# A change to a kernel

A Trainium2 kernel in raw Bass. Each change is traced through the code before it is run; then its result is given, and at the end why.

## The inputs

From the reference program:

~~~python
kernel_name = 'mk_xattn_ffn_d1_seqx_r8_f8f17d'
~~~

The reference program's inputs, by name, type and shape:

~~~text
x: float32 [2, 256, 256]
ctx_512: float32 [2, 512, 64]
L0_xattn_Wq: float32 [2048, 256]
L0_xattn_w_kc_q: float32 [16, 128, 192]
L0_xattn_w_kc_kv: float32 [16, 128, 64]
L0_xattn_W_qr: float32 [16, 192, 64]
L0_xattn_W_kr: float32 [16, 64, 64]
L0_xattn_Wo: float32 [256, 2048]
L0_ffn_gate_weight: float32 [32, 256]
L0_ffn_e_score_correction_bias: float32 [32]
L0_ffn_w1: float32 [32, 128, 256]
L0_ffn_w3: float32 [32, 128, 256]
L0_ffn_w2: float32 [32, 256, 128]
L0_ffn_ws1: float32 [128, 256]
L0_ffn_ws3: float32 [128, 256]
L0_ffn_ws2: float32 [256, 128]
~~~

## The kernel

This version passes the check below. Parts that the changes do not touch are left out, as marked.

~~~python
from contextlib import ExitStack
import numpy as np
import concourse.bass as bass
from concourse import mybir
ALU = mybir.AluOpType
ACT = mybir.ActivationFunctionType
AX = mybir.AxisListType
F32 = mybir.dt.float32
F32R = mybir.dt.float32r
U32 = mybir.dt.uint32
P = 128
B, S, D = 2, 256, 256
L, DC = 512, 64
H, K, R, CQ = 16, 128, 64, 192
T = B * S
TT = T // P
ND = D // P
LC = L // P
HALF = CQ // 2
E, G, GE, TOPG, TOPK, I = 32, 4, 8, 2, 4, 128
SCALE = 2.5
EPS = 1e-5
HG = 4
NG = H // HG
NPG = HG // 2
NP = H // 2
NQT = 3
TAIL = 2 * HALF - P
REST = HALF - TAIL
WM = HG * (D + CQ)
WG = NPG * NQT * P + NPG * P
WN = HG * (DC + D)
WGRP = WM + WG + WN
TILES = H * B * (S // P)
TPG = TILES // NG
WE = 2 * ND * I + D
NX = E + 1
BLK = 64
NU = E
DIR = 12
NG_U = NU - DIR
XG, XS, YS, GS = 4, 4, 4, 4
NK = TT * TOPK
C_LT, C_ONE, C_IOTA, C_PAD, C_VAL, C_TS, C_TI, C_END = 0, P, P + E, P + E + BLK, P + 2 * E + BLK, P + 2 * E + BLK + NK, \
    P + 3 * E + BLK + NK, P + 4 * E + BLK + NK
C_OV, C_END = C_END, C_END + E
SPL_M = 3
GRPS = TILES // 4
QR, PR = 3, 4
LOOK, ALAG, CLAG = 2, 5, 7
PACE = 3
BY_V = (1, 3)
def build(nc, x, ctx_kv, w_attn, w_gate, gate_bias, w_exp, rope_q, rope_kv, ident_in, iota_in, w_sh, moe_c, iota_t, xn_dram, y_dram, out):
    with ExitStack() as stack:
        def sb(name, shape, dt=F32):
            return stack.enter_context(nc.sbuf_tensor(name, shape, dt))
        def sem(name):
            return stack.enter_context(nc.semaphore(name))
        x_sb = sb("x_sb", [P, TT, D])
        xn = sb("xn", [P, TT, D])
        xnT = sb("xnT", [P, 2, ND, T], F32R)
        nmat = sb("nmat", [P, NP, D])
        rope = sb("rope", [P, NQT, 2, S])
        rtmp = sb("rtmp", [P, 4, T])
        kdup = sb("kdup", [P, 2, B * L], F32R)
        prob = sb("prob", [P, 3, L])
        pT = sb("pT", [P, PR, LC, S])
        ctmp = sb("ctmp", [P, 2, S])
        ctT = sb("ctT", [P, NP, T])
# ... lines 70 to 104 left out
        found = sb("found", [P, E])
        idx = sb("idx", [P, 2, NU], U32)
        eo = sb("eo", [P, E], U32)
        place = sb("place", [P, 2, NK], U32)
        placef = sb("placef", [P, 3, NK])
        wsum = sb("wsum", [P, TT, 3])
        wslot = sb("wslot", [P, DIR])
        tokf = sb("tokf", [P, DIR])
        shift = sb("shift", [P, TT, 1])
        stage = sb("stage", [P, NU])
        epsc = sb("epsc", [P, 1])
        warm = sb("warm", [P, 2])
        early = ExitStack()
        def sb_early(name, shape, dt=F32):
            return early.enter_context(nc.sbuf_tensor(name, shape, dt))
# ... lines 120 to 127 left out
        bank = [stack.enter_context(nc.psum_tensor(f"bank{i}", [P, 512], F32)) for i in range(8)]
# ... lines 129 to 144 left out
        cnt_ps = bank[7][0:E, 0:E]
        inv_ps = bank[7][0:BLK, 0:2 * NU]
        xt_ps = bank[3]
        hu_ps = bank[0:2]
        gt_ps = bank[6]
        acc_ps = (bank[4], bank[7])
        sw_ps = bank[7][0:BLK, D:D + 2 * DIR]
        yu_ps = (bank[2], bank[5])
        def half_of(g):
            return (g % 2) * WGRP
        def wq(g, i, dc):
            a = half_of(g) + i * (D + CQ) + dc * P
            return wring[:, a:a + P]
        def wkcq(g, i):
            a = half_of(g) + i * (D + CQ) + D
            return wring[:, a:a + CQ]
        def wqrT(g, j, k):
            a = half_of(g) + WM + (j * NQT + k) * P
            return wring[:, a:a + P]
        def wkrT(g, j):
            a = half_of(g) + WM + NPG * NQT * P + j * P
            return wring[:, a:a + P]
        def wkv(g, i):
            a = half_of(g) + WM + WG + i * DC
            return wring[:, a:a + DC]
        def woT(g, i):
            a = half_of(g) + WM + WG + HG * DC + i * D
            return wring[:, a:a + D]
        m_v = msplit[:, 0:2 * ND * NPG * NQT * P].rearrange("p (s d j k n) -> p s d j k n", s=2, d=ND, j=NPG, k=NQT)
        moe = kvtab[:, :, :, :].rearrange("p n a c -> p (n a c)")
        rt_flat = rtmp[:, :, :].rearrange("p a t -> p (a t)")
        w_shared = rt_flat[:, 0:WE]
        xT_f = kvr[:, :, :, :].rearrange("p n a c -> p (n a c)").rearrange("p (d t) -> p d t", d=ND)
        xraw_T = pT[:, :, :, :].rearrange("p r c s -> p (r c s)")[:, 0:ND * T].rearrange("p (d t) -> p d t", d=ND)
        lgT = masked[:, :, :].rearrange("p t e -> p (t e)")
        eq_v = prob[:, 0, :]
        sh_s, sh_g = prob[:, 1, :], prob[:, 2, :]
        ct_flat = ctT[:, :, :].rearrange("p n t -> p (n t)")
        ones = xnT[:, :, :, :].rearrange("p a d t -> p (a d t)")
        one_ov, one_st = ones[:, 0:T], ones[:, T:2 * T]
        one_both = ones[:, 0:2 * T].rearrange("p (s i e) -> p s i e", s=2, e=E)
        one_r = ones[:, 2 * T:4 * T].rearrange("p (i r) -> p i r", r=BLK)
        sel_a, sel_b, em_a = ct_flat[:, 4 * T:5 * T], ct_flat[:, 5 * T:6 * T], ct_flat[:, 6 * T:6 * T + T // 2]
        xg = rope[:, :, :, :].rearrange("p k a s -> p (k a) s")
        xTu = nmat[:, 0:XS, :].rearrange("p r (d q) -> p r d q", d=ND)
        yu = nmat[:, XS:XS + YS, :]
        kv_flat = kv[:, :, :].rearrange("p n c -> p (n c)")
        su = kv_flat[:, 0:2 * I].rearrange("p (r n) -> p r n", r=2)
        gu = kv_flat[:, 2 * I:4 * I].rearrange("p (r n) -> p r n", r=2)
        gTu = ctmp[:, :, :].rearrange("p a s -> p (a s)")[:, 0:GS * P].rearrange("p (r n) -> p r n", r=GS)
        one_hot = kdup[:, :, :].rearrange("p a t -> p (a t)").rearrange("p (r i t) -> p r i t", r=2, i=2)
        yd = xnT[:, :, :, :].rearrange("p a d t -> p (a d t)").rearrange("p (r i a d) -> p r i a d", r=2, i=2, a=2)
        tokens = rt_flat[:, 2 * T:3 * T]
        w_both = ct_flat[:, 6 * T:6 * T + 2 * NK * DIR].rearrange("p (s i e) -> p s i e", s=2, e=DIR)
        w_ov, w_st = w_both[:, 0, :, :], w_both[:, 1, :, :]
        y4 = ctT[:, :, :].rearrange("p n t -> p (n t)").rearrange("p (t k d) -> p t k d", t=TT, k=TOPK)
        iota_over = moe[:, C_OV:C_END]
        lower, ones_e, iota_b = moe[:, C_LT:C_ONE], moe[:, C_ONE:C_IOTA], moe[:, C_IOTA:C_PAD]
        pad_row, val_row = moe[:, C_PAD:C_VAL], moe[:, C_VAL:C_TS]
        tri_s, tri_i = moe[0:E, C_TS:C_TI], moe[0:E, C_TI:C_OV]
        probs = [prob[:, 0, :], prob[:, 1, :], prob[:, 2, :], xn[:, 0:2, :].rearrange("p t d -> p (t d)")]
        wide = xn[:, 2:4, :].rearrange("p t (s m) -> p t s m", s=2)
        def f(ap):
            return ap.bitcast(F32)
        d_x = sem("d_x"); d_kv = sem("d_kv"); d_const = sem("d_const"); d_rope = sem("d_rope"); d_gate = sem("d_gate")
        d_wm = [[sem(f"d_wm{i}_{j}") for j in range(HG)] for i in range(2)]
        d_wg = [sem(f"d_wg{i}") for i in range(2)]
        d_wn = [sem(f"d_wn{i}") for i in range(2)]
        d_ws = sem("d_ws")
        d_sh = sem("d_sh"); d_moe = sem("d_moe"); d_xn = [sem(f"d_xn{i}") for i in range(TT)]
        d_xg = [sem(f"d_xg{i}") for i in range(XG)]; d_yu = [sem(f"d_yu{i}") for i in range(YS // 2)]
        d_y4 = [sem(f"d_y4{i}") for i in range(TT * TOPK)]
        d_out = sem("d_out")
# ... lines 218 to 220 left out
        kv_roped = sem("kv_roped")
        xT_mm = sem("xT_mm"); xT_hi = sem("xT_hi"); xT_lo = sem("xT_lo")
        kT_mm = sem("kT_mm"); kT_hi = sem("kT_hi"); kT_lo = sem("kT_lo")
        wk_full = sem("wk_full"); wk_out = sem("wk_out"); m_lo = sem("m_lo")
        rope_a = sem("rope_a"); rope_p = sem("rope_p")
        q_lo = sem("q_lo")
        s_mm = sem("s_mm"); s_max = sem("s_max"); s_exp = sem("s_exp"); s_inv = sem("s_inv")
        t_mm = sem("t_mm"); t_out = sem("t_out"); t_outv = sem("t_outv")
        r_mm = sem("r_mm"); s_wide = sem("s_wide"); pv_mm = sem("pv_mm"); c_half = sem("c_half"); c_sum = sem("c_sum")
        o_mm = sem("o_mm"); x1_done = sem("x1_done"); x1_stat = sem("x1_stat"); x2_std = sem("x2_std"); x2_mv = sem("x2_mv"); x2_n = sem("x2_n")
        y_mm = sem("y_mm"); y_fa = sem("y_fa"); n_mm = sem("n_mm"); n_ev = sem("n_ev"); rs_done = sem("rs_done"); lg_n = sem("lg_n")
        gs_mm = sem("gs_mm"); gate_c = sem("gate_c")
        lgT_mm = sem("lgT_mm"); lgT_ev = sem("lgT_ev"); lg_mm = sem("lg_mm"); lg_sc = sem("lg_sc")
        sh1_mm = sem("sh1_mm"); sh3_mm = sem("sh3_mm"); sh_silu = sem("sh_silu"); sh_gated = sem("sh_gated")
        sh_mm = sem("sh_mm"); sh_sum = sem("sh_sum")
        em_done = sem("em_done"); cnt_mm = sem("cnt_mm"); rank_mm = sem("rank_mm"); ov_done = sem("ov_done")
        base_mm = sem("base_mm"); cmp_done = sem("cmp_done"); eo_mm = sem("eo_mm"); eo_done = sem("eo_done")
        st_done = sem("st_done"); ov_one = sem("ov_one"); r_done = sem("r_done")
        inv_mm = sem("inv_mm"); idx_done = sem("idx_done")
        placed = sem("placed")
        xt_mm = sem("xt_mm"); xt_ev = sem("xt_ev"); hu_mm = sem("hu_mm"); su_done = sem("su_done"); gu_done = sem("gu_done")
        gt_mm = sem("gt_mm"); gt_ev = sem("gt_ev"); yu_mm = sem("yu_mm"); yu_ev = sem("yu_ev")
        fill_in = sem("fill_in"); q_own = sem("q_own"); q_swap = sem("q_swap")
        d_iota = sem("d_iota"); w_one = sem("w_one"); sw_mm = sem("sw_mm"); sw_done = sem("sw_done")
        oh_done = sem("oh_done"); yd_hi = sem("yd_hi"); acc_mm = sem("acc_mm")
        fin = sem("fin")
        PLAN = [
            {2: "M0", 3: "M1", 4: "-P0 -P1 -P2 A0", 5: "-N0 -N1", 6: "B0", 7: "C0 G0", 8: "M2 M3", 9: "A1 G1", 10: "B1 R0 R1 R2", 11: "C1", 13: "N0", 15: "P0 P1 P2"},
            {0: "-N1", 3: "M0 M1", 6: "A0 B0 M2", 7: "G0 M3 C0", 9: "z0 A1 B1", 10: "R0 R1 R2", 11: "C1", 12: "G1", 14: "P0 P1", 15: "P2 N0"},
            {1: "-N1", 2: "M0", 3: "M1", 6: "A0 B0", 7: "M2 C0", 8: "G0 M3", 10: "A1 B1", 11: "R0 R1 R2 C1", 13: "N0", 14: "G1", 15: "N1"},
            {0: "-P0 -P1 -P2", 2: "O0 O1 O2 O3", 8: "O4", 11: "S0", 15: "O5 O6"},
        ]
        def steps(t):
            g = t // TPG
            for s in PLAN[g].get(t % TPG, "").split():
                yield (g, s[1], int(s[2])) if s[0] == "-" else (g + 1, s[0], int(s[1]))
        PROLOGUE = [(0, s[0], int(s[1])) for s in "W6 M0 W2 X0 M1 W3 A0 B0 x0 G0 C0 M2 W5 z0 M3 R0 K0 R1 R2 A1 B1 C1 G1".split()]
        SEQ = PROLOGUE + [s for t in range(TILES) for s in steps(t)]
        USED = [s for s in SEQ if s[1] in "MGABCN" or (s[1] in "RP" and s[2] == NQT - 1)]
        USE = {s: u for u, s in enumerate(USED)}
        BY_DVE = [(NPG * g + i, "xyz".index(kind)) for g, kind, i in SEQ if kind in "xyz"]
        BY_POOL = [(p, k) for p in range(NP) for k in range(NQT) if (p, k) not in BY_DVE]
        TURNED = [s for s in USED if s[1] in "ABC"]
        def use(g, kind, i):
            return USE[g, kind, i]
        N_DONE = [max(use(g, kind, i) for kind, i in (("N", 1), ("M", HG - 1), ("G", 1))) + 1 for g in range(NG)]
        Q_DONE = [[max(use(g, kind, j) for kind in "ABC") + 1 for j in range(NPG)] for g in range(NG)]
        def await_out(eng, t):
            n, r = divmod(t, 4)
            k = len([i for i in range(r + 1) if i in BY_V])
            if r + 1 > k or n:
                eng.wait_ge(t_out, (4 - len(BY_V)) * n + r + 1 - k)
            if k or (n and BY_V):
                eng.wait_ge(t_outv, len(BY_V) * n + k)
        def m_parts(u, i):
            src = work[u % 2][:, 0:ND * CQ].rearrange("p (d a n) -> p d a n", d=ND, a=2)
            j = i // 2
            hd = i % 2
            own = [m_v[:, s, :, j, hd, :].rearrange("p d (a n) -> p d a n", a=2) for s in range(2)]
            rest = [m_v[:, s, :, j, 2, :].rearrange("p d (a i n) -> p d a i n", a=2, i=2)[:, :, :, hd, :] for s in range(2)]
            return [(own[0], own[1], src[:, :, :, 0:TAIL]), (rest[0], rest[1], src[:, :, :, TAIL:HALF])]
        block = stack.enter_context(nc.Block())
        def rope_tile(eng, link, g, j, k, scratch):
            if g >= 1:
                eng.wait_ge(wk_full, use(g - 1, "RP"[j], 2) + 1)
            own, other = abuf[:, j, k, :], abuf[:, j, NQT + k, :]
            cos = rope[:, k, 0, :].unsqueeze(1).to_broadcast([P, B, S])
            sin = rope[:, k, 1, :].unsqueeze(1).to_broadcast([P, B, S])
            t0, t1 = rtmp[:, scratch, :], rtmp[:, scratch + 1, :]
            eng.tensor_tensor(t0.rearrange("p (b s) -> p b s", b=B), own.rearrange("p (b s) -> p b s", b=B), cos, ALU.mult)
            link(eng.tensor_tensor(t1.rearrange("p (b s) -> p b s", b=B), other.rearrange("p (b s) -> p b s", b=B), sin,
                                   ALU.mult))
            return eng.tensor_tensor(roped[:, j, k, :], t0, t1, ALU.add)
        def await_roped(eng, p, k):
            if (p, k) in BY_DVE:
                eng.wait_ge(rope_a, BY_DVE.index((p, k)) + 1)
            else:
                eng.wait_ge(rope_p, BY_POOL.index((p, k)) + 1)
        def await_ropes(eng):
            eng.wait_ge(rope_p, len(BY_POOL))
            if BY_DVE:
                eng.wait_ge(rope_a, len(BY_DVE))
        @block.sync
        def _(sp):
            sp.dma_start(x_sb[:, :, :], x).then_inc(d_x, 16)
            def load_group(g, part):
                if part[0] == "m":
                    a, n, s = int(part[1]) * (D + CQ), D + CQ, d_wm[g % 2][int(part[1])]
                else:
                    a, n, s = {"g": (WM, WG, d_wg[g % 2]), "n": (WM + WG, WN, d_wn[g % 2])}[part]
                sp.dma_start(wring[:, half_of(g) + a:half_of(g) + a + n], w_attn[g, :, a:a + n]).then_inc(s, 16)
# ... lines 312 to 316 left out
            sp.dma_start(kvtab[:, :, :, :], rope_kv).then_inc(d_kv, 16)
            sp.dma_start(rope[:, :, :, :], rope_q).then_inc(d_rope, 16)
            load_group(0, "g")
            load_group(0, "n")
# ... lines 321 to 331 left out
            def load_expert(e):
                sp.dma_start(wall[:, e * WE:(e + 1) * WE], w_exp[e]).then_inc(d_ws, 16)
            held = 0
            for n, end in enumerate((WGRP, 2 * WGRP, 2 * WGRP + SPL_M * 2 * WE, 2 * WGRP + SPL_M * 2 * WE + 4 * NQT * T)):
                if n == 0:
                    sp.wait_ge(wk_full, N_DONE[NG - 2])
                elif n == 1:
                    sp.wait_ge(wk_full, N_DONE[NG - 1])
                elif n == 2:
                    sp.wait_ge(wk_full, max(*Q_DONE[NG - 1], N_DONE[NG - 1]))
                else:
# ... lines 343 to 359 left out
            for j in range(NG_U // 2):
                sp.wait_ge(yu_ev, j + 1)
                r = 2 * j % YS
                sp.dma_start(y_dram[2 * j * P:(2 * j + 2) * P, :].rearrange("(r p) d -> p r d", r=2), yu[:, r:r + 2, :]) \
                  .then_inc(d_yu[j % (YS // 2)], 16)
            for tt in range(TT):
                sp.wait_ge(fin, tt + 1)
# ... lines 367 to 369 left out
        def _(pe):
            def split3(out_ap, a_hi, a_lo, b_hi, b_lo, first, last):
                pe.matmul(out_ap, a_hi, b_hi, start=first, stop=False)
                pe.matmul(out_ap, a_hi, b_lo, start=False, stop=False)
                return pe.matmul(out_ap, a_lo, b_hi, start=False, stop=last)
            def fill(n):
                for _ in range(n):
                    pe.matmul(pv_ps[:, 0:S], prob[:, 0, 0:P], prob[:, 0, 0:S], start=True, stop=True)
            def bank_free(u):
                if u >= 2:
                    g, kind, i = USED[u - 2]
                    if kind == "M":
                        pe.wait_ge(m_lo, HG * g + i + 1)
                    elif kind in "RP":
                        pe.wait_ge(q_lo, NPG * g + "RP".index(kind) + 1)
                    else:
                        pe.wait_ge(wk_out, u - 1)
                        if kind in "ABC":
                            pe.wait_ge(q_swap, TURNED.index((g, kind, i)) + 1)
            def step(g, kind, i):
# ... lines 390 to 418 left out
                elif kind in "RP":
# ... lines 420 to 428 left out
                    else:
                        pe.matmul(work[u % 2][:, :], gmat[:, j, i, :], roped[:, j, i, :],
                                  start=False, stop=True, skip_group_check=True).then_inc(wk_full, 1)
                elif kind == "W":
                    fill(i)
# ... lines 434 to 446 left out
                elif kind == "O":
                    pe.wait_ge(wk_out, len(USED))
                    pe.wait_ge(q_lo, NP)
                    pe.wait_ge(c_sum, 2 * i + 2)
# ... lines 451 to 456 left out
                elif kind == "S":
                    for tt in range(TT):
                        pe.matmul(o_ps[tt // 2][:, (tt % 2) * D:(tt % 2 + 1) * D], ident[:, :], x_sb[:, tt, :],
                                  start=False, stop=False, skip_group_check=True)
            def scores(t):
                n, hh, st = t // 4, (t // 2) % 2, t % 2
                p, b = divmod(n, 2)
                pe.wait_ge(q_lo, p + 1)
                if t == 0:
                    pe.wait_ge(kT_lo, 2)
                if t >= 3:
                    pe.wait_ge(s_exp, t - 2)
                q = qsp[:, p % QR, hh, b * S + st * P:b * S + (st + 1) * P]
                pe.matmul(s_ps[t % 3][:, :], q, kdup[:, 0, b * L:(b + 1) * L], start=True, stop=False)
                pe.matmul(s_ps[t % 3][:, :], q, kdup[:, 1, b * L:(b + 1) * L], start=False, stop=True) \
                  .then_inc(s_mm, 1)
            def transposes(t):
                pe.wait_ge(s_exp, t + 1)
                if t >= 2:
                    await_out(pe, t - 2)
                for lc in range(LC):
                    mm = pe.transpose(t_ps[t % 2][:, lc * P:(lc + 1) * P], probs[t % 4][:, lc * P:(lc + 1) * P],
                                      ident[:, :])
                mm.then_inc(t_mm, 1)
            def quotients(n):
                pe.wait_ge(s_wide, n + 1)
                for st in range(2):
                    mm = pe.transpose(pv_ps[:, S + st * P:S + (st + 1) * P], wide[:, n % 2, st, :], ident[:, :])
                mm.then_inc(r_mm, 1)
            def attend(n):
                b = n % 2
                await_out(pe, 4 * n + 3)
                if n >= 1:
                    pe.wait_ge(c_sum, n)
                for lc in range(LC):
                    for hh in range(2):
                        mm = pe.matmul(pv_ps[hh * DC:(hh + 1) * DC, 0:S], kvr[:, b * LC + lc, 0, :],
                                       pT[:, (2 * n + hh) % PR, lc, :], start=(lc == 0), stop=(lc == LC - 1))
                        if lc == LC - 1:
                            mm.then_inc(pv_mm, 1)
# ... lines 497 to 502 left out
            for t in range(TILES):
# ... lines 504 to 506 left out
                n, late = divmod(t - ALAG, 4)
                if late == 0 and n >= 0:
                    attend(n)
                if late == 1 and n >= 0:
                    quotients(n)
                for s in steps(t):
# ... lines 513 to 526 left out
            def rows_T(k, bank_of, rows, signal):
                for tt in range(2 * k, 2 * k + 2):
                    for dc in range(ND):
                        mm = pe.transpose(bank_of[k][:, (dc * 2 + tt % 2) * P:(dc * 2 + tt % 2 + 1) * P],
                                          rows[:, tt, dc * P:(dc + 1) * P], ident[:, :])
                mm.then_inc(signal, 1)
            def keep_busy(n):
                for _ in range(n):
                    pe.matmul(bank[0][:, :], kdup[:, 0, 0:P], kdup[:, 0, 0:L], start=True, stop=True)
            def logits_T(k):
                for dc in range(ND):
                    for tt in range(2 * k, 2 * k + 2):
                        mm = pe.matmul(lgT_ps[tt * E:(tt + 1) * E, :], gateT[:, dc, :], xraw_T[:, dc, tt * P:(tt + 1) * P],
                                       start=(dc == 0), stop=(dc == ND - 1))
                mm.then_inc(lgT_mm, 1)
            def slot_weights():
                pe.wait_ge(w_one, 2)
                for k in range(NK):
                    mm = pe.matmul(sw_ps, f(one_r[:, k, :]), w_both[:, :, k, :], start=(k == 0), stop=(k == NK - 1))
                mm.then_inc(sw_mm, 1)
            def combine(p):
                pe.wait_ge(yu_ev, NG_U // 2 + p + 1)
                pe.wait_ge(oh_done, p + 1)
                for i in range(2):
                    for hl in range(2):
                        for tt in range(TT):
                            mm = pe.matmul(acc_ps[tt // 2][:, (tt % 2) * D:(tt % 2 + 1) * D],
                                           one_hot[:, p % 2, i, tt * P:(tt + 1) * P], yd[:, p % 2, i, hl, :],
                                           start=(p == 0 and i == 0 and hl == 0 and tt % 2 == 0),
                                           stop=(p == DIR // 2 - 1 and i == 1 and hl == 1 and tt % 2 == 1), skip_group_check=True)
                mm.then_inc(acc_mm, 1)
            def x_rows(j):
                if j >= 1:
                    pe.wait_ge(xt_ev, j)
                for u in (2 * j, 2 * j + 1):
                    pe.wait_ge(d_xg[u % XG], 16 * (u // XG + 1))
                    for dc in range(ND):
                        mm = pe.transpose(xt_ps[:, (u % 2 * ND + dc) * P:(u % 2 * ND + dc + 1) * P],
                                          xg[:, u % XG, dc * P:(dc + 1) * P], ident[:, :])
                mm.then_inc(xt_mm, 1)
            def hidden(j):
                pe.wait_ge(xt_ev, j + 1)
                if j >= 2:
                    pe.wait_ge(gu_done, j - 1)
                for u in (2 * j, 2 * j + 1):
                    for dc in range(ND):
                        for s, w in enumerate((over_w[u], u * WE)):
                            mm = pe.matmul(hu_ps[j % 2][s * BLK:(s + 1) * BLK, (u % 2) * 2 * I:(u % 2 + 1) * 2 * I],
                                           xTu[:, u % XS, dc, s * BLK:(s + 1) * BLK],
                                           wall[:, bass.ds(w + dc * 2 * I, 2 * I)], start=(dc == 0), stop=(dc == ND - 1))
                mm.then_inc(hu_mm, 1)
            def g_rows(j):
                pe.wait_ge(gu_done, j + 1)
                if j >= 1:
                    pe.wait_ge(gt_ev, j)
                for i in range(2):
                    mm = pe.transpose(gt_ps[:, i * P:(i + 1) * P], gu[:, i, :], ident[:, :])
                mm.then_inc(gt_mm, 1)
            def out_rows(j):
                pe.wait_ge(gt_ev, j + 1)
                if j == 0:
                    pe.wait_ge(sh_sum, TT)
                if j >= 2:
                    pe.wait_ge(yu_ev, j - 1)
                for u in (2 * j, 2 * j + 1):
                    for s, w in enumerate((over_w[u], u * WE)):
                        mm = pe.matmul(yu_ps[j % 2][s * BLK:(s + 1) * BLK, (u % 2) * D:(u % 2 + 1) * D],
                                       gTu[:, u % GS, s * BLK:(s + 1) * BLK],
                                       wall[:, bass.ds(w + 2 * ND * I, D)], start=True, stop=True)
                mm.then_inc(yu_mm, 1)
            def shared_hidden(w, signal):
                for dc in range(ND):
                    a = dc * 2 * I + w * I
                    mm = pe.matmul(sh_ps[w][:, :], w_shared[:, a:a + I], xT_f[:, dc, :], start=(dc == 0), stop=(dc == ND - 1))
                mm.then_inc(signal, 1)
            def shared_out(k):
                for tt in range(2 * k, 2 * k + 2):
                    mm = pe.matmul(sy_ps[k][:, (tt % 2) * D:(tt % 2 + 1) * D], sh_g[:, tt * P:(tt + 1) * P],
                                   w_shared[:, 2 * ND * I:2 * ND * I + D], start=True, stop=True)
                mm.then_inc(sh_mm, 1)
            for k in range(TT // 2):
# ... lines 608 to 624 left out
            for tt in range(TT - 1):
                pe.matmul(rank_ps[:, (tt + 1) * E:], ones_e[:, 0:1].to_broadcast([P, P]),
                          emask[:, tt, :].unsqueeze(1).to_broadcast([P, TT - 1 - tt, E]),
                          start=(tt == 0), stop=False, skip_group_check=True)
            mm = pe.matmul(rank_ps, lower, emask[:, :, :].rearrange("p t e -> p (t e)"), start=False, stop=True,
                           skip_group_check=True)
            mm.then_inc(rank_mm, 1)
            pe.wait_ge(ov_done, 1)
            pe.matmul(base_ps, over[0:E, 2, 0:1].to_broadcast([E, P]), tri_s, start=True, stop=True).then_inc(base_mm, 1)
            pe.matmul(incl_ps, tri_i, over[0:E, 2, :], start=True, stop=True).then_inc(base_mm, 1)
            pe.wait_ge(cmp_done, 1)
            pe.matmul(eo_ps, ones_e[0:E, :], found[0:E, :], start=True, stop=True).then_inc(eo_mm, 1)
            keep_busy(9)
            pe.wait_ge(eo_done, 1)
            over_w = []
            for u in range(0, NU, 8):
                _, regs = nc.values_load_multi_w_load_instructions(
                    eo[0:1, u:u + 8], [mybir.EngineType.PE], min_val=0, max_val=(E - 1) * WE,
# ... lines 643 to 650 left out
                mm = pe.matmul(inv_ps, one_r[:, k, :], one_both[:, :, k, :], start=(k == 0), stop=(k == NK - 1))
            mm.then_inc(inv_mm, 1)
            pe.wait_ge(n_ev, TT // 2)
            pe.wait_ge(d_sh, 16)
            shared_hidden(0, sh1_mm)
            shared_hidden(1, sh3_mm)
            pe.wait_ge(d_ws, 16 * E)
            for j in range(NU // 2 + 3):
                if j == 1:
                    hidden(0)
                if j < NU // 2:
                    x_rows(j)
                if j == 0:
                    pe.wait_ge(sh_gated, 1)
                    shared_out(0)
                if j == 1:
                    shared_out(1)
                    slot_weights()
                if 2 <= j < NU // 2 + 2:
                    g_rows(j - 2)
                if 2 <= j <= NU // 2:
                    hidden(j - 1)
                if j == NU // 2 + 1:
                    out_rows(j - 2)
                if j - 3 >= NG_U // 2:
                    combine(j - 3 - NG_U // 2)
                if 2 <= j < NU // 2 + 1:
                    out_rows(j - 2)
        @block.scalar
        def _(act):
            act.wait_ge(ln_mv, TT)
            act.activation(std[:, 0:TT, 0], mv[:, 0:TT, 1], ACT.Sqrt, bias=epsc[:, :]).then_inc(ln_std, 1)
            act.activation(warm[:, 0:1], epsc[:, :], ACT.Exp)
            def step(g, kind, i):
                if kind in "MGABCN":
                    u = use(g, kind, i)
                    act.wait_ge(wk_full, u + 1)
                if kind == "M":
                    if g >= 1:
                        act.wait_ge(wk_full, Q_DONE[g - 1][i // 2])
                    parts = m_parts(u, i)
                    for dst, _, src in parts[:-1]:
                        act.copy(dst, src)
                    act.copy(parts[-1][0], parts[-1][2]).then_inc(wk_out, 1)
                elif kind == "G":
                    if g >= 1:
                        act.wait_ge(wk_full, use(g - 1, "RP"[i], 2) + 1)
                    act.copy(gmat[:, i, :, :].rearrange("p k n -> p (k n)"), work[u % 2][:, 0:NQT * P]).then_inc(wk_out, 1)
                elif kind == "N":
                    act.copy(nmat[:, NPG * g + i, :], work[u % 2][:, 0:D]).then_inc(wk_out, 1)
                elif kind in "ABC":
                    k = "ABC".index(kind)
                    if g >= 1:
                        await_roped(act, NPG * (g - 1) + i, k)
                    act.copy(abuf[:, i, k, :], work[u % 2][:, :]).then_inc(q_own, 1)
                    act.copy(abuf[0:TAIL, i, NQT + k, :], work[u % 2][TAIL:P, :]).then_inc(wk_out, 1)
                elif kind in "RP" and i == NQT - 1:
                    p = NPG * g + "RP".index(kind)
                    u = use(g, kind, i)
# ... lines 710 to 713 left out
                    act.copy(qsp[R:P, p % QR, 1, :], work[u % 2][R:P, :]).then_inc(wk_out, 1)
                elif kind == "X":
                    act.wait_ge(xT_mm, 1)
                    for dc in range(ND):
                        act.copy(xnT[:, 0, dc, :], t_ps[dc][:, :]).then_inc(xT_hi, 1)
                elif kind == "K":
                    act.wait_ge(kT_mm, 1)
                    for n in range(2):
                        act.copy(kdup[:, 0, n * L:(n + 1) * L], s_ps[n][:, :]).then_inc(kT_hi, 1)
            def exps(t):
                act.wait_ge(s_max, t + 1)
                if t >= 4:
                    act.wait_ge(t_mm, t - 3)
                act.activation(probs[t % 4], s_ps[t % 3][:, :], ACT.Exp, bias=nmax[:, t:t + 1],
                               accum_out=psum_e[:, t:t + 1]).then_inc(s_exp, 1)
            def prob_out(t):
                hb = t // 2
                act.wait_ge(t_mm, t + 1)
                if hb >= PR:
                    act.wait_ge(pv_mm, 2 * ((hb - PR) // 2) + 2)
                act.copy(pT[:, hb % PR, :, (t % 2) * P:(t % 2 + 1) * P],
                         t_ps[t % 2][:, :].rearrange("p (c q) -> p c q", c=LC)).then_inc(t_out, 1)
            def quotient_rows(n):
                act.wait_ge(r_mm, n + 1)
                if n >= 2:
                    act.wait_ge(c_sum, n - 1)
                act.copy(ctmp[:, n % 2, :], pv_ps[:, S:2 * S]).then_inc(c_half, 1)
# ... lines 741 to 744 left out
            for t in range(TILES):
# ... lines 746 to 748 left out
                n, late = divmod(t - CLAG, 4)
                if late == 0 and n >= 0:
                    quotient_rows(n)
                for s in steps(t):
# ... lines 753 to 766 left out
            def normal(tt):
                act.activation(xn[:, tt, :], x_sb[:, tt, :], ACT.Identity, bias=shift[:, tt, :], scale=rstd[:, TT + tt, :]) \
                   .then_inc(x2_n, 1)
# ... lines 770 to 783 left out
            def x_evict(j):
                act.wait_ge(xt_mm, j + 1)
                if j >= XS // 2:
                    act.wait_ge(hu_mm, j - XS // 2 + 1)
                r = 2 * j % XS
                act.copy(xTu[:, r:r + 2, :, :].rearrange("p r d q -> p (r d q)"), xt_ps[:, :]).then_inc(xt_ev, 1)
            def gT_evict(j):
                act.wait_ge(gt_mm, j + 1)
                if j >= GS // 2:
                    act.wait_ge(yu_mm, j - GS // 2 + 1)
                r = 2 * j % GS
                act.copy(gTu[:, r:r + 2, :].rearrange("p r n -> p (r n)"), gt_ps[:, 0:2 * P]).then_inc(gt_ev, 1)
            def silu(j):
                act.wait_ge(hu_mm, j + 1)
                if j >= 1:
                    act.wait_ge(gu_done, j)
                act.activation(su[:, :, :], hu_ps[j % 2][:, :].rearrange("p (r n) -> p r n", r=2)[:, :, 0:I], ACT.Silu) \
                   .then_inc(su_done, 1)
            def weighted_high(p):
                j = NG_U // 2 + p
                act.wait_ge(yu_mm, j + 1)
                act.wait_ge(sw_done, 2)
                if p >= 2:
                    act.wait_ge(acc_mm, p - 1)
                for i in range(2):
                    last = act.activation(yd[:, p % 2, i, 0, :], yu_ps[j % 2][:, i * D:(i + 1) * D], ACT.Copy,
                                          scale=wslot[:, 2 * p + i:2 * p + i + 1])
                last.then_inc(yd_hi, 1)
            for j in range(NU // 2 + 2):
                if j < NU // 2:
# ... lines 814 to 821 left out
        def _(dve):
            links = [0]
            def link(ins):
                links[0] += 1
                ins.then_inc(chain_v, 1)
                dve.wait_ge(chain_v, links[0])
            def norm_rows(o, got, signal):
                dve.wait_ge(got, 1)
                link(dve.reciprocal(rstd[:, o:o + TT, 0], std[:, o:o + TT, 0]))
                for tt in range(TT):
                    dve.tensor_scalar(xn[:, tt, :], x_sb[:, tt, :], mv[:, o + tt, 0:1], rstd[:, o + tt, :],
                                      ALU.subtract, ALU.mult).then_inc(signal, 1)
# ... lines 834 to 880 left out
            def row_max(t):
                dve.wait_ge(s_mm, t + 1)
                dve.tensor_reduce(nmax[:, t:t + 1], s_ps[t % 3][:, :], AX.X, ALU.max, negate=True).then_inc(s_max, 1)
            def inverse(n):
                dve.wait_ge(s_exp, 4 * n + 4)
                dve.reciprocal(rsum[:, 4 * n:4 * n + 4], psum_e[:, 4 * n:4 * n + 4]).then_inc(s_inv, 1)
                if n >= 2:
                    dve.wait_ge(r_mm, n - 1)
                dve.wait_ge(s_inv, n + 1)
                dve.tensor_copy(wide[:, n % 2, :, :].rearrange("p s (h d) -> p s h d", h=2),
                                rsum[:, 4 * n:4 * n + 4].rearrange("p (h s) -> p s h", h=2).unsqueeze(3).to_broadcast([P, 2, 2, DC])) \
                   .then_inc(s_wide, 1)
            def prob_out(t):
                hb = t // 2
                dve.wait_ge(t_mm, t + 1)
                if hb >= PR:
                    dve.wait_ge(pv_mm, 2 * ((hb - PR) // 2) + 2)
                dve.tensor_copy(pT[:, hb % PR, :, (t % 2) * P:(t % 2 + 1) * P],
                                t_ps[t % 2][:, :].rearrange("p (c q) -> p c q", c=LC)).then_inc(t_outv, 1)
            def ctx(n):
                p, b = divmod(n, 2)
                dve.wait_ge(pv_mm, 2 * n + 2)
                dve.wait_ge(c_half, n + 1)
                dve.tensor_tensor(ctT[:, p, b * S:(b + 1) * S], pv_ps[:, 0:S], ctmp[:, n % 2, :], ALU.mult).then_inc(c_sum, 1)
# ... lines 905 to 982 left out
            def top_weights():
                eq = eq_v.rearrange("p (t k e) -> p t k e", t=TT, k=TOPK)
                sel = sel_b.rearrange("p (t k e) -> p t k e", t=TT, k=TOPK)
                link(dve.tensor_tensor(sel, eq, sc[:, :, :].unsqueeze(2).to_broadcast([P, TT, TOPK, E]), ALU.mult))
                link(dve.tensor_reduce(topw[:, 0, :, :], sel, AX.X, ALU.add))
                link(dve.tensor_reduce(wsum[:, :, 0], topw[:, 0, :, :], AX.X, ALU.add))
                link(dve.tensor_scalar(wsum[:, :, 1], wsum[:, :, 0], 1e-20, None, ALU.add))
                link(dve.reciprocal(wsum[:, :, 2], wsum[:, :, 1]))
                link(dve.scalar_tensor_tensor(topw[:, 1, :, :], topw[:, 0, :, :], SCALE, wsum[:, :, 2:3].to_broadcast([P, TT, TOPK]),
                                              ALU.mult, ALU.mult))
# ... lines 993 to 1025 left out
            def places():
# ... lines 1027 to 1034 left out
                link(dve.tensor_tensor(placef[:, 1, :], placef[:, 1, :], pickr[:, 0, :], ALU.add))
                link(dve.scalar_tensor_tensor(topw[:, 0, :, :].rearrange("p t k -> p (t k)"), placef[:, 1, :], float(NG_U * P),
                                              topw[:, 1, :, :].rearrange("p t k -> p (t k)"), ALU.is_lt, ALU.mult))
                dve.tensor_scalar(place[:, 1, :], placef[:, 1, :], float(NG_U * P - 1), None, ALU.min).then_inc(placed, 1)
            def weight_ones():
                tw = topw[:, 1, :, :].rearrange("p t k -> p (t k)")
                link(dve.scalar_tensor_tensor(vals[:, :], pick[:, :], 4096.0, tw, ALU.is_ge, ALU.mult))
                dve.tensor_tensor(w_st, eq_v.rearrange("p (i e) -> p i e", e=E)[:, :, NG_U:NU],
                                  vals[:, :].unsqueeze(2).to_broadcast([P, NK, DIR]), ALU.mult).then_inc(w_one, 1)
                link(dve.tensor_tensor(w_ov, iota_over[:, NG_U:NU].unsqueeze(1).to_broadcast([P, NK, DIR]),
                                       pickr[:, 1, :].unsqueeze(2).to_broadcast([P, NK, DIR]), ALU.is_equal))
                dve.tensor_tensor(w_ov, w_ov, tw.unsqueeze(2).to_broadcast([P, NK, DIR]), ALU.mult).then_inc(w_one, 1)
                link(dve.tensor_copy(tokf[:, :], idx[:, 1, NG_U:NU]))
            def hot_rows(p):
                if p == 0:
                    dve.wait_ge(d_iota, 16)
                    dve.wait_ge(sw_mm, 1)
                    for n in range(2):
                        dve.tensor_copy(wslot[n * BLK:(n + 1) * BLK, :], sw_ps[:, n * DIR:(n + 1) * DIR]).then_inc(sw_done, 1)
                    dve.wait_ge(sw_done, 2)
                if p >= 2:
                    dve.wait_ge(acc_mm, p - 1)
                for i in range(2):
                    mm = dve.tensor_scalar(one_hot[:, p % 2, i, :], tokens, tokf[:, 2 * p + i:2 * p + i + 1], None, ALU.is_equal)
                mm.then_inc(oh_done, 1)
            def weighted_rows(p):
                j = NG_U // 2 + p
                dve.wait_ge(yu_mm, j + 1)
                if p >= 2:
                    dve.wait_ge(acc_mm, p - 1)
                dve.wait_ge(yd_hi, p + 1)
                for i in range(2):
                    last = dve.scalar_tensor_tensor(yd[:, p % 2, i, 1, :], yu_ps[j % 2][:, i * D:(i + 1) * D], wslot[:, 2 * p + i:2 * p + i + 1],
                                                    yd[:, p % 2, i, 0, :].bitcast(F32), ALU.mult, ALU.subtract)
                last.then_inc(yu_ev, 1)
            def add_rows(lo, hi):
                for i in range(lo, hi):
                    tt, k = divmod(i, TOPK)
                    dve.wait_ge(d_y4[i], 16)
                    link(dve.scalar_tensor_tensor(x_sb[:, tt, :], y4[:, tt, k, :], topw[:, 0, tt, k:k + 1], x_sb[:, tt, :],
                                                  ALU.mult, ALU.add))
            def tables():
                dve.wait_ge(inv_mm, 1)
                for n in range(2):
                    last = dve.tensor_copy(stage[n * BLK:(n + 1) * BLK, :], inv_ps[:, n * NU:(n + 1) * NU])
                link(last)
                link(dve.scalar_tensor_tensor(found[:, :], stage[:, :], 0.0, pad_row, ALU.is_equal, ALU.mult))
                link(dve.scalar_tensor_tensor(idx[:, 0, :], stage[:, :], -1.0, found[:, :], ALU.add, ALU.add))
                dve.tensor_scalar(idx[:, 1, :], idx[:, 0, :], T - 1, None, ALU.bitwise_and).then_inc(idx_done, 1)
            def gated(j):
                dve.wait_ge(su_done, j + 1)
                if j >= 1:
                    dve.wait_ge(gt_mm, j)
                dve.tensor_tensor(gu[:, :, :], hu_ps[j % 2][:, :].rearrange("p (r n) -> p r n", r=2)[:, :, I:2 * I], su[:, :, :],
                                  ALU.mult).then_inc(gu_done, 1)
            def y_evict(j):
                dve.wait_ge(yu_mm, j + 1)
                r = 2 * j % YS
                if j >= YS // 2:
                    dve.wait_ge(d_yu[j % (YS // 2)], 16 * (j // (YS // 2)))
                dve.tensor_copy(yu[:, r:r + 2, :].rearrange("p r n -> p (r n)"), yu_ps[j % 2][:, :]).then_inc(yu_ev, 1)
            dve.wait_ge(d_gate, 48)
            dve.wait_ge(d_moe, 16)
# ... lines 1098 to 1103 left out
            dve.tensor_tensor(sh_g, sh_ps[1][:, :], sh_s, ALU.mult).then_inc(sh_gated, 1)
            weight_ones()
            places()
            def shared_sum(k):
                dve.wait_ge(sh_mm, k + 1)
                for tt in range(2 * k, 2 * k + 2):
                    dve.tensor_tensor(x_sb[:, tt, :], sy_ps[k][:, (tt % 2) * D:(tt % 2 + 1) * D], x_sb[:, tt, :], ALU.add) \
                       .then_inc(sh_sum, 1)
            shared_sum(0)
            for j in range(1, NU // 2 + 2):
                if j <= NU // 2:
                    gated(j - 1)
                if j == 1:
                    shared_sum(1)
                if j - 2 >= NG_U // 2 - 1 and j - 1 - NG_U // 2 < DIR // 2:
                    hot_rows(j - 1 - NG_U // 2)
                if 2 <= j < NG_U // 2 + 2:
                    y_evict(j - 2)
                elif j >= 2:
                    weighted_rows(j - 2 - NG_U // 2)
                if j - 4 >= NG_U // 2:
                    p = j - 4 - NG_U // 2
                    add_rows(PACE * p, PACE * (p + 1))
            add_rows(PACE * (DIR // 2 - 2), NK)
            dve.wait_ge(acc_mm, DIR // 2)
            for tt in range(TT):
                dve.tensor_tensor(x_sb[:, tt, :], acc_ps[tt // 2][:, (tt % 2) * D:(tt % 2 + 1) * D], x_sb[:, tt, :], ALU.add) \
                   .then_inc(fin, 1)
        @block.gpsimd
        def _(pool):
            links = [0]
            def link(ins):
                links[0] += 1
                ins.then_inc(chain_p, 1)
                pool.wait_ge(chain_p, links[0])
            pool.wait_ge(d_kv, 32)
            hd = DC // 2
            for b in range(B):
                rows = slice(b * LC, (b + 1) * LC)
                pool.tensor_tensor(kvr[:, rows, 0, :], kv[:, rows, :], kvtab[:, :, 0, :], ALU.mult)
                pool.tensor_tensor(kvr[:, rows, 1, 0:hd], kv[:, rows, hd:DC], kvtab[:, :, 1, 0:hd], ALU.mult)
                link(pool.tensor_tensor(kvr[:, rows, 1, hd:DC], kv[:, rows, 0:hd], kvtab[:, :, 1, hd:DC], ALU.mult))
            link(pool.tensor_tensor(kvr[:, :, 0, :], kvr[:, :, 0, :], kvr[:, :, 1, :], ALU.add))
            pool.tensor_copy(kvr[:, :, 1, :], kvr[:, :, 0, :]).then_inc(kv_roped, 1)
            def ropes(g, j):
                p = NPG * g + j
                for k in range(NQT):
                    if (p, k) in BY_DVE:
                        continue
                    pool.wait_ge(wk_out, use(g, "ABC"[k], j) + 1)
                    pool.wait_ge(q_swap, TURNED.index((g, "ABC"[k], j)) + 1)
                    rope_tile(pool, link, g, j, k, 2).then_inc(rope_p, 1)
                    await_roped(pool, p, k)
            pool.wait_ge(d_rope, 16)
            for g in range(NG):
                for j in range(NPG):
                    ropes(g, j)
            def gather(u):
                if u >= XG:
                    pool.wait_ge(xt_mm, (u - XG) // 2 + 1)
                pool.indirect_dma_start(xg[:, u % XG, :], None, xn_dram, bass.IndirectOffsetOnAxis(idx[:, 1, u:u + 1], 0)) \
                    .then_inc(d_xg[u % XG], 16)
            def collect(tt, k):
                i = tt * TOPK + k
                pool.indirect_dma_start(y4[:, tt, k, :], None, y_dram, bass.IndirectOffsetOnAxis(place[:, 1, i:i + 1], 0)) \
                    .then_inc(d_y4[i], 16)
            for tt in range(TT):
                pool.wait_ge(d_xn[tt], 16)
            pool.wait_ge(idx_done, 1)
            for u in range(XG):
                gather(u)
            for u in range(XG, NU):
                gather(u)
            pool.wait_ge(placed, 1)
            for r in range(YS // 2):
                pool.wait_ge(d_yu[r], 16 * (NG_U // YS))
            G2 = NG_U // 2
            gates = {0: (acc_mm, 1), 1: (yu_mm, G2 + 2), 3: (hu_mm, G2 + 4), 5: (yu_mm, G2 + 3), 6: (hu_mm, G2 + 5), 8: (yu_mm, G2 + 4),
                     9: (hu_mm, G2 + 6), 11: (yu_mm, G2 + 5)}
            for i in range(NK):
                if i in gates:
                    pool.wait_ge(*gates[i])
                collect(*divmod(i, TOPK))
def rope_tables(length, dim):
    inv = (np.float32(1.0) / np.float32(10000.0) ** (np.arange(0, dim, 2, dtype=np.float32) / np.float32(dim)))
    f = np.arange(length, dtype=np.float32)[:, None] * inv.astype(np.float32)[None, :]
    return np.repeat(np.sin(f), 2, axis=-1), np.repeat(np.cos(f), 2, axis=-1)
def tile_rows():
    own = [[(h, a * HALF + i) for a in range(2) for i in range(TAIL)] for h in range(2)]
    rest = [(h, a * HALF + TAIL + i) for a in range(2) for h in range(2) for i in range(REST)]
    return [np.array(t) for t in (own[0], own[1], rest)]
def kernel(x, ctx_512, L0_xattn_Wq, L0_xattn_w_kc_q, L0_xattn_w_kc_kv, L0_xattn_W_qr, L0_xattn_W_kr, L0_xattn_Wo,
           L0_ffn_gate_weight, L0_ffn_e_score_correction_bias, L0_ffn_w1, L0_ffn_w3, L0_ffn_w2, L0_ffn_ws1,
           L0_ffn_ws3, L0_ffn_ws2):
    import concourse.bacc as bacc
    from concourse.bass_utils import run_bass_kernel_spmd
    a = np.asarray
    c = np.ascontiguousarray
    f32 = np.float32
    x_l = c(a(x).reshape(TT, P, D).transpose(1, 0, 2))
    kv_l = c(a(ctx_512).reshape(B * LC, P, DC).transpose(1, 0, 2))
    w_attn = np.zeros((NG, P, WGRP), f32)
    wq = a(L0_xattn_Wq).reshape(NG, HG, K, D)
    wkcq = a(L0_xattn_w_kc_q).reshape(NG, HG, K, CQ)
    w_attn[:, :, 0:WM] = np.concatenate([wq, wkcq], axis=3).transpose(0, 2, 1, 3).reshape(NG, K, WM)
    wqr, wkr = a(L0_xattn_W_qr), a(L0_xattn_W_kr)
# ... lines 1210 to 1226 left out
    def expert(w1, w3, w2):
        up = np.stack([w.transpose(0, 2, 1).reshape(-1, ND, P, I) for w in (w1, w3)], 3)
        return np.concatenate([up.transpose(0, 2, 1, 3, 4).reshape(-1, P, 2 * ND * I), w2.transpose(0, 2, 1)], axis=2)
# ... lines 1230 to 1246 left out
    row = np.arange(P)[:, None]
    moe_c[:, C_PAD:C_VAL] = TOPK * T + 1 + np.arange(NU) * P + row
    tk = np.arange(NK)
    moe_c[:, C_VAL:C_TS] = (tk % TOPK) * T + (tk // TOPK) * P + row + 1
    moe_c[0:E, C_TS:C_TI] = np.triu(np.ones((E, E), f32), 1)
    moe_c[0:E, C_TI:C_OV] = np.triu(np.ones((E, E), f32))
    moe_c[:, C_OV:C_END] = BLK * (1 + np.arange(E))
    nc = bacc.Bacc("TRN2", target_bir_lowering=False, num_devices=1)
    arrays = {"x": x_l, "ctx_kv": kv_l, "w_attn": w_attn, "w_gate": gate_l, "gate_bias": bias_l, "w_exp": c(w_exp),
              "rope_q": rope_q, "rope_kv": rope_kv, "ident": ident, "iota": iota, "w_sh": c(w_sh), "moe_c": moe_c,
              "iota_t": c(np.broadcast_to(np.arange(T, dtype=f32), (P, T)))}
    aps = [nc.dram_tensor(f"in_{n}", v.shape, mybir.dt.from_np(v.dtype), kind="ExternalInput").ap()
           for n, v in arrays.items()]
    xn_dram = nc.dram_tensor("xn_rows", (T, D), F32, kind="Internal").ap()
    y_dram = nc.dram_tensor("y_rows", (NG_U * P, D), F32, kind="Internal").ap()
    out = nc.dram_tensor("out_rows", (T, D), F32, kind="ExternalOutput").ap()
# ... lines 1263 to 1266 left out
~~~

## The check

Each version is built for the chip and then run in the instruction-level simulator with its race detector on. The run must end, and the outputs must be finite and agree with the reference within bounds. A version can fail by a data race, a semaphore race, a deadlock, NaN or inf, wrong values, a read of memory that it has not written, or a refusal by the build. The simulator fills memory that was never written with NaN and refuses most reads of bytes that still belong to an earlier tile.

## Change 1, to the kernel above

~~~diff
--- before.py
+++ after.py
@@ -37,9 +37,9 @@
 NX = E + 1
 BLK = 64
 NU = E
-DIR = 12
+DIR = 10
 NG_U = NU - DIR
-XG, XS, YS, GS = 4, 4, 4, 4
+XG, XS, YS, GS = 16, 4, 4, 4
 NK = TT * TOPK
 C_LT, C_ONE, C_IOTA, C_PAD, C_VAL, C_TS, C_TI, C_END = 0, P, P + E, P + E + BLK, P + 2 * E + BLK, P + 2 * E + BLK + NK, \
     P + 3 * E + BLK + NK, P + 4 * E + BLK + NK
@@ -185,7 +185,7 @@
         one_both = ones[:, 0:2 * T].rearrange("p (s i e) -> p s i e", s=2, e=E)
         one_r = ones[:, 2 * T:4 * T].rearrange("p (i r) -> p i r", r=BLK)
         sel_a, sel_b, em_a = ct_flat[:, 4 * T:5 * T], ct_flat[:, 5 * T:6 * T], ct_flat[:, 6 * T:6 * T + T // 2]
-        xg = rope[:, :, :, :].rearrange("p k a s -> p (k a) s")
+        xg = pT[:, :, :, :].rearrange("p r c s -> p (r c) s")
         xTu = nmat[:, 0:XS, :].rearrange("p r (d q) -> p r d q", d=ND)
         yu = nmat[:, XS:XS + YS, :]
         kv_flat = kv[:, :, :].rearrange("p n c -> p (n c)")
@@ -242,7 +242,7 @@
         gt_mm = sem("gt_mm"); gt_ev = sem("gt_ev"); yu_mm = sem("yu_mm"); yu_ev = sem("yu_ev")
         fill_in = sem("fill_in"); q_own = sem("q_own"); q_swap = sem("q_swap")
         d_iota = sem("d_iota"); w_one = sem("w_one"); sw_mm = sem("sw_mm"); sw_done = sem("sw_done")
-        oh_done = sem("oh_done"); yd_hi = sem("yd_hi"); acc_mm = sem("acc_mm")
+        acc_tt = sem("acc_tt"); oh_done = sem("oh_done"); yd_hi = sem("yd_hi"); acc_mm = sem("acc_mm")
         fin = sem("fin")
         PLAN = [
             {2: "M0", 3: "M1", 4: "-P0 -P1 -P2 A0", 5: "-N0 -N1", 6: "B0", 7: "C0 G0", 8: "M2 M3", 9: "A1 G1", 10: "B1 R0 R1 R2", 11: "C1", 13: "N0", 15: "P0 P1 P2"},
@@ -552,9 +552,18 @@
                         for tt in range(TT):
                             mm = pe.matmul(acc_ps[tt // 2][:, (tt % 2) * D:(tt % 2 + 1) * D],
                                            one_hot[:, p % 2, i, tt * P:(tt + 1) * P], yd[:, p % 2, i, hl, :],
-                                           start=(p == 0 and i == 0 and hl == 0 and tt % 2 == 0),
-                                           stop=(p == DIR // 2 - 1 and i == 1 and hl == 1 and tt % 2 == 1), skip_group_check=True)
+                                           start=(p == 0 and i == 0 and hl == 0 and tt % 2 == 0), stop=False, skip_group_check=True)
                 mm.then_inc(acc_mm, 1)
+            def combine_last(p):
+                pe.wait_ge(yu_ev, NG_U // 2 + p + 1)
+                pe.wait_ge(oh_done, p + 1)
+                for tt in range(TT):
+                    for i in range(2):
+                        for hl in range(2):
+                            mm = pe.matmul(acc_ps[tt // 2][:, (tt % 2) * D:(tt % 2 + 1) * D],
+                                           one_hot[:, p % 2, i, tt * P:(tt + 1) * P], yd[:, p % 2, i, hl, :],
+                                           start=False, stop=(i == 1 and hl == 1 and tt % 2 == 1), skip_group_check=True)
+                    mm.then_inc(acc_tt, 1)
             def x_rows(j):
                 if j >= 1:
                     pe.wait_ge(xt_ev, j)
@@ -672,7 +681,9 @@
                     hidden(j - 1)
                 if j == NU // 2 + 1:
                     out_rows(j - 2)
-                if j - 3 >= NG_U // 2:
+                if j == NU // 2 + 2:
+                    combine_last(DIR // 2 - 1)
+                elif j - 3 >= NG_U // 2:
                     combine(j - 3 - NG_U // 2)
                 if 2 <= j < NU // 2 + 1:
                     out_rows(j - 2)
@@ -1125,8 +1136,8 @@
                     p = j - 4 - NG_U // 2
                     add_rows(PACE * p, PACE * (p + 1))
             add_rows(PACE * (DIR // 2 - 2), NK)
-            dve.wait_ge(acc_mm, DIR // 2)
             for tt in range(TT):
+                dve.wait_ge(acc_tt, tt + 1)
                 dve.tensor_tensor(x_sb[:, tt, :], acc_ps[tt // 2][:, (tt % 2) * D:(tt % 2 + 1) * D], x_sb[:, tt, :], ALU.add) \
                    .then_inc(fin, 1)
         @block.gpsimd
@@ -1170,19 +1181,13 @@
             for tt in range(TT):
                 pool.wait_ge(d_xn[tt], 16)
             pool.wait_ge(idx_done, 1)
-            for u in range(XG):
-                gather(u)
-            for u in range(XG, NU):
+            for u in range(NU):
                 gather(u)
             pool.wait_ge(placed, 1)
             for r in range(YS // 2):
-                pool.wait_ge(d_yu[r], 16 * (NG_U // YS))
-            G2 = NG_U // 2
-            gates = {0: (acc_mm, 1), 1: (yu_mm, G2 + 2), 3: (hu_mm, G2 + 4), 5: (yu_mm, G2 + 3), 6: (hu_mm, G2 + 5), 8: (yu_mm, G2 + 4),
-                     9: (hu_mm, G2 + 6), 11: (yu_mm, G2 + 5)}
+                pool.wait_ge(d_yu[r], 16 * len(range(r, NG_U // 2, YS // 2)))
+            pool.wait_ge(sw_mm, 1)
             for i in range(NK):
-                if i in gates:
-                    pool.wait_ge(*gates[i])
                 collect(*divmod(i, TOPK))
 def rope_tables(length, dim):
     inv = (np.float32(1.0) / np.float32(10000.0) ** (np.arange(0, dim, 2, dtype=np.float32) / np.float32(dim)))
~~~

### Trace

1. Hunks in order.
- `DIR` 12→10: `NG_U` = 22, `NG_U // 2` = 11, `DIR // 2` = 5; resizes `wslot`, `tokf`, `sw_ps`, `w_both`, `y_dram`.
- `XG` 4→16: sixteen `d_xg` semaphores and slots.
- `xg` moves from `rope` to `pT`, which `xraw_T` also aliases.
- New semaphore `acc_tt`.
- `combine` always has `stop=False`; new `combine_last` runs `tt` outermost and increments `acc_tt` per tile; banks `acc_ps` = (`bank[4]`, `bank[7]`).
- PE loop calls `combine_last(4)` at j = 18.
- DVE tail waits `acc_tt >= tt + 1` instead of `acc_mm >= DIR // 2`.
- Pool: one gather loop, new `d_yu` counts, `gates` removed, `pool.wait_ge(sw_mm, 1)` added before `collect` writes `y4`.

2. Shapes. `pT` is [P, 4, 4, 256]; `(r c) s` gives 16 rows of 256 = D, so `xg[:, u % 16, :]` stays inside. `w_both` covers `ct_flat` 3072 to 3072 + 2·16·10 = 3392, inside 8·512 = 4096. `sw_ps` is columns 256 to 276 of bank 7. `y_dram` has 22·128 rows, and the store for j = 10 ends at row 22·128. Net 13 new semaphores (12 `d_xg`, one `acc_tt`); the total cannot be formed because declarations are partly left out.

3. Do the gathers into `pT` overtake its earlier readers? Gathers 0 to 15 wait only on `d_xn` and `idx_done`. `idx_done` comes from `tables`, after `dve.wait_ge(inv_mm, 1)`. `inv_mm` sits on a matmul issued after `attend` and `logits_T` in PE order: the routing needs the logits. The Trainium skill, PSUM — Partial Sum Buffer, states that matmuls start and complete in program order, so those reads of `pT` and `xraw_T` are complete. The copies that write `xraw_T` precede those matmuls. The route lines are left out, so other readers of `xraw_T` cannot be listed. On the printed lines `inv_mm` closes it.

4. Slot reuse of `xg`. Gather u = 16 waits `xt_mm >= 1` (x_rows(0) read slots 0, 1). u = 17 waits 1; u = 31 waits (15 // 2) + 1 = 8, and x_rows(7) read slots 14, 15. `x_rows` waits `d_xg[u % 16] >= 16·(u // 16 + 1)`: 16 for u < 16, 32 after. The second DMA on a semaphore is issued only after PE has passed the wait for 16. Ordered both ways.

5. `d_yu` counts. SP stores j = 0..10 on `d_yu[j % 2]`: six on 0, five on 1. `len(range(0, 11, 2))` = 6, giving 96; `len(range(1, 11, 2))` = 5, giving 80. Both are full totals. `y_evict(10)` waits `d_yu[0] >= 80`, five stores (j = 0..8), and store 10 needs `yu_ev >= 11`, which that very copy raises.

6. Removed gates: is `y4` safe? `y4` covers all of `ctT`; tile tt, k occupies 256·(4·tt + k). `w_both` at 3072..3392 is slots 12 and 13, read by `slot_weights`, which `sw_mm >= 1` now covers directly. `sel_b` (2560..3072) is read in `top_weights`, ahead of `places` in DVE order, and pool waits `placed`. The other gates waited on `acc_mm`, `yu_mm`, `hu_mm`, whose operands are `kdup`, `xnT`, `ctmp`, `nmat`, `wall`; none is `ctT`. `add_rows` keeps `d_y4[i]`. `slot_weights` raises `sw_mm` at PE j = 1 behind its wait for `w_one`, and the gathers that PE needs by then stand ahead of the pool wait for `sw_mm`, so no cycle arises.

7. Loop counts with `NG_U // 2` = 11. PE: `combine(j - 14)` for j = 14..17 gives p = 0..3, `acc_mm` ends at 4; j = 18 gives `combine_last(4)`. DVE: `hot_rows(j - 12)` for j = 12..16 gives p = 0..4; `y_evict` 0..10 for j = 2..12; `weighted_rows(j - 13)` for j = 13..17 gives 0..4, so `yu_ev` reaches 16, which `combine_last(4)` asks (11 + 4 + 1). The largest `acc_mm` wait is p − 1 = 3, reachable. `add_rows` covers 0..8 for j = 15..17, then `add_rows(9, 16)`. `hot_rows(4)` at j = 16 needs `combine(2)` at PE j = 16, which needs `yu_ev >= 14` from DVE j = 15: no cycle. The scalar loop calling `weighted_high` is left out.

8. Accumulation flags. `start` stays on p = 0, tt = 0 and tt = 2, one per bank; tt = 1 and 3 use disjoint columns. `combine_last` has no start and puts `stop` on the last matmul of each bank. `combine(0)` needs `oh_done >= 1`, which follows the `sw_ps` copies out of bank 7 through `dve.wait_ge(sw_done, 2)`. The sums come out as before.

9. The new tail: does DVE read a bank PE is still writing? Layout of `acc_ps[tt // 2][:, (tt % 2) * D:...]`: tt 0 is bank 4 columns 0..256, tt 1 bank 4 columns 256..512, tt 2 and 3 the same in bank 7, all 128 partitions. `combine_last` runs four matmuls for tt 0, increments `acc_tt` to 1, then goes straight on to four matmuls into bank 4 columns 256..512 with no wait. DVE passes `dve.wait_ge(acc_tt, 1)` and reads bank 4 columns 0..256.

Does an earlier DVE wait already cover tt 1's matmuls? `add_rows(9, 16)` waits only on `d_y4` and `chain_v`. `weighted_rows(4)` waits `yu_mm >= 16`, `acc_mm >= 3` and `yd_hi`, all raised before `combine_last`, which itself waits on `weighted_rows(4)`. The removed `acc_mm >= DIR // 2` wait was the only one placing the read after every matmul. PE has no wait on `fin`. So the read for tt 0 and the writes for tt 1 are unordered in bank 4, in all four quadrants. The same holds for tt 2 (`acc_tt >= 3`) against the tt 3 writes in bank 7. The reads for tt 1 and tt 3 are clean.

The Trainium skill, PSUM — Partial Sum Buffer, states that two engines on one bank and quadrant collide even at disjoint columns, and that the guard must go by bank, not address. The same page allows a read in mid-group only when synchronised, and this one is not. This is raw Bass, so nothing adds the order. Finding: an unordered PE write and DVE read of one PSUM bank.

10. `acc_tt` itself: one producer, four increments attached to matmuls in order, waits 1..4. No ambiguity. SP's `fin` waits remain per tile, each after that tile's add.

11. Weighing. Steps 2 to 8 and 10 close on printed lines, with a residual doubt about left-out readers of `pT` and the semaphore total. Step 9 does not close: the missing order between the tt 0 read and the tt 1 writes in bank 4 exists on every schedule, though real overlap in time depends on how late `add_rows` ends. The bytes are disjoint, so a detector that went only by address would let it pass with right values. The forecast is a PSUM bank conflict reported as a data race at the final `tensor_tensor` for tt 0.

Verdict before the run: it fails with a data race (chance of passing: 17 in 100).

### Result

The version failed with a data race.

~~~text
PsumBankConflict: PSUM bank conflict (core 0): DVE READ(bank4) and the earlier PE WRITE(bank4) both use PSUM bank 4, partitions 0-31, and nothing orders them: the earlier instruction is PE instruction #1319 and engine DVE is only synchronized with PE instructions through #1315.
Prior Instruction I-2830 :  PE Matmult out=[dt.float32@bank4_set+256:[[512, 128], [1, 256]]] in=[dt.float32r@xnT_set+768:[[2048, 128], [1, 256]], dt.float32r@kdup_set+640:[[2048, 128], [1, 128]]] start_tensor_calc=False stop_tensor_calc=True tile_size=(128, 128) tile_position=(0, 0)  update:S[acc_tt]++1
Current Instruction I-4464 : DVE TensorTensor wait:S[acc_tt]>=1 out=[dt.float32@x_sb_set:[[1024, 128], [1, 256]]] in=[dt.float32@bank4_set:[[512, 128], [1, 256]], dt.float32@x_sb_set:[[1024, 128], [1, 256]]] op=AluOpType.add  update:S[fin]++1
~~~

## Trying a fix

Step 9 found it: PE #1319 is tile 1's last matmul, writing `bank4` columns 256 to 512; the DVE read for tile 0 knows PE only through #1315, from `acc_tt>=1`. The wait must count both tiles of a bank; the same slip in bank 7 is mended.

~~~diff
--- before.py
+++ after.py
@@ -1138,5 +1138,5 @@
             add_rows(PACE * (DIR // 2 - 2), NK)
             for tt in range(TT):
-                dve.wait_ge(acc_tt, tt + 1)
+                dve.wait_ge(acc_tt, 2 * (tt // 2) + 2)
                 dve.tensor_tensor(x_sb[:, tt, :], acc_ps[tt // 2][:, (tt % 2) * D:(tt % 2 + 1) * D], x_sb[:, tt, :], ALU.add) \
                    .then_inc(fin, 1)
~~~

The waits become 2, 2, 4, 4, so each bank is read only after its last matmul, while bank 4 may still be read during bank 7's writes. Four increments exist, so no deadlock arises, and increments 3 and 4 follow the counted two in PE order. The reported read stands near the end of the kernel, so few later accesses remain; wrong values, or a left-out line tied to `DIR`, are the remaining risk. Chance of passing: 90 in 100.

The patched version passed the check.

The run confirms that waits of 2, 2, 4 and 4 order each bank's reads after its last matmul; the patched version was not run on a chip. This cures the fault without surplus order. It gives up the read of each bank's first tile after its own four matmuls, an overlap the bank does not allow. Reading bank 4 beside bank 7's writes remains. The bank 7 half was not tested alone.

## Why change 1 failed

The rule that decides the case is in the Trainium skill, PSUM — Partial Sum Buffer: two engines on one bank and quadrant must be ordered even at disjoint columns. Before the change the same add stood behind `dve.wait_ge(acc_mm, DIR // 2)`, which followed every matmul of both banks.

By that page a chip raises `PSUM_COLLISION` and colliding reads mostly return wrong data, when the two accesses overlap in time; near the edge of the overlap the data can be wrong without the error (not run).

The trace in hindsight. Step 9 decided it and holds. Steps 2, 3, 6 and 7 rested partly on left-out lines: the semaphore declarations, other readers of `pT`, the call of `top_weights`, and the scalar loop. The patched version keeps those changes and passes, which settles them for the build and the simulator only. Step 11's doubt is settled: for two engines in PSUM the detector goes by bank and quadrant, not by address alone. The second pair of step 9, tile 2 against tile 3 in bank 7, went unreported, and the patched version does not have it.

To carry over. When a wait on a finished PSUM accumulation is split into finer signals, map each signal to its bank and check that the reader's wait covers every matmul into that bank and quadrant, not only those into the columns it reads, or that the matmuls it does not cover wait for the read.
